# A change to a kernel

A Trainium2 kernel in raw Bass. Each change is traced through the code before it is run; then its result is given, and at the end why.

## The inputs

From the reference program:

~~~python
kernel_name = 'mk_decoder_postln_d1_seqx_r4_461b4e'
~~~

The reference program's inputs, by name, type and shape:

~~~text
x: float32 [8, 256, 256]
ctx_1024: float32 [8, 256, 256]
L0_attn_diff: float32 [4, 256, 256]
L0_attn_h_in_proj_w: float32 [1024, 256]
L0_attn_h_conv_w: float32 [512, 4]
L0_attn_h_conv_b: float32 [512]
L0_attn_h_x_proj_w: float32 [48, 512]
L0_attn_h_dt_proj_w: float32 [512, 16]
L0_attn_h_dt_proj_b: float32 [512]
L0_attn_h_A_log: float32 [512, 16]
L0_attn_h_D_param: float32 [512]
L0_attn_h_out_proj_w: float32 [256, 512]
L0_attn_d_in_proj_w: float32 [1024, 256]
L0_attn_d_conv_w: float32 [512, 4]
L0_attn_d_conv_b: float32 [512]
L0_attn_d_x_proj_w: float32 [48, 512]
L0_attn_d_dt_proj_w: float32 [512, 16]
L0_attn_d_dt_proj_b: float32 [512]
L0_attn_d_A_log: float32 [512, 16]
L0_attn_d_D_param: float32 [512]
L0_attn_d_out_proj_w: float32 [256, 512]
L0_xattn_Wq: float32 [256, 256]
L0_xattn_bq: float32 [256]
L0_xattn_Wk: float32 [256, 256]
L0_xattn_bk: float32 [256]
L0_xattn_Wv: float32 [256, 256]
L0_xattn_bv: float32 [256]
L0_xattn_Wo: float32 [256, 256]
L0_xattn_bo: float32 [256]
L0_xattn_W1: float32 [256, 1024]
L0_xattn_b1: float32 [1024]
L0_xattn_W2: float32 [1024, 256]
L0_xattn_b2: float32 [256]
L0_xattn_ln1_g: float32 [256]
L0_xattn_ln1_b: float32 [256]
L0_xattn_ln2_g: float32 [256]
L0_xattn_ln2_b: float32 [256]
L0_ffn_router_w: float32 [160, 256]
L0_ffn_expert_bias: float32 [160]
L0_ffn_w_gate: float32 [160, 128, 256]
L0_ffn_w_down: float32 [160, 256, 128]
L0_ffn_w_gate_shared: float32 [128, 256]
L0_ffn_w_down_shared: float32 [256, 128]
~~~

## The kernel

This version passes the check below. Parts that the changes do not touch are left out, as marked.

~~~python
import concourse.bass as bass
from concourse import mybir
from contextlib import ExitStack
import numpy as np
FP32 = mybir.dt.float32
BF16 = mybir.dt.bfloat16
I32 = mybir.dt.int32
U8 = mybir.dt.uint8
U32 = mybir.dt.uint32
ACT = mybir.ActivationFunctionType
ALU = mybir.AluOpType
AX = mybir.AxisListType
P = 128
NB, T, D = 8, 256, 256
# ... lines 15 to 20 left out
R = 16
# ... lines 22 to 30 left out
LEAD = 2
LEAD_I = 2
FF = 1024
KF = FF // P
NE, TOPK, INTER = 160, 8, 128
CAP = NT
NTILE = NT // P
NBLK = NT * TOPK // P + NE
BJ = NBLK // 3
LN_EPS = 1e-5
SCALE = 1.0 / 16.0
UNROLL = 8
TURNS = NBLK // UNROLL
SURE = NT * TOPK // P // UNROLL
# ... lines 45 to 50 stand in the diff
NOVER = NT * TOPK // (NEAR + 1)
ROWS_X = LIM + NOVER * REST
X_BYTES, W_BYTES = 4 * XW, 4 * P * (KD * INTER + D)
FAR = 1 << 20
TAKEN, PICKED = 3.0e38, 1.0e38
LIFT = 1 << 18
NY = 4
ROWS = ("bv", "bo", "ln1_g", "ln1_b", "b2", "ln2_g", "ln2_b")
def whole(t):
    return t[tuple(slice(None) for _ in t.shape)]
class Sig:
    def __init__(self, sem, per):
        self.sem, self.per = sem, per
    def at(self, b, c, due=False):
        v = b * self.per + c
        return (not isinstance(v, int) or v > 0) if due else v
def decoder_kernel(nc, a, out):
    ctx = ExitStack()
    with ctx:
# ... lines 70 to 73 left out
        def sig(name, per=1):
            return Sig(ctx.enter_context(nc.semaphore(name)), per)
# ... lines 76 to 78 left out
        yp_dram = nc.dram_tensor("yp_dram", (NT * TOPK, D), FP32, kind="Internal").ap()
# ... lines 80 to 109 left out
        pairs = sb("pairs", [P, NTILE * TOPK])
# ... lines 111 to 177 left out
        scat = sig("scat", 16 * QT * TOPK)
# ... lines 179 to 195 left out
        inf_all = sb("inf_all", [P, NI, SG, T])
# ... lines 197 to 201 left out
        fT = sb("fT", [P, KD, T])
# ... lines 203 to 219 left out
        key = sb("key", [P, QT, NE])
# ... lines 221 to 225 left out
        pairs_i = key[:, 0, 0:NTILE * TOPK].bitcast(I32)
        top = sb("top", [P, QT, TOPK])
        ti = sb("ti", [P, QT, TOPK], U32)
        pr = sb("pr", [P, QT, TOPK])
        psm = sb("psm", [P, QT])
        ad_f = sb("ad_f", [P, QT, TOPK])
        ad_i = [sb(f"ad_i{i}", [P, QT, TOPK], I32) for i in range(2)]
# ... lines 233 to 239 left out
        x2aT_6, x2aT_7, x2T_7 = du[0][:, 0:2, :], du[0][:, 2:4, :], du[0][:, 0:2, :]
        x2e_7 = th[:, :, :].rearrange("p c t -> p (c t)")[:, 0:QT * XW].rearrange("p (q w) -> p q w", q=QT)
        rows_of = {NB - 3: x2e[1], NB - 2: x2e[0], NB - 1: x2e_7}
# ... lines 243 to 261 left out
        L5, L6, L7 = NB - 3, NB - 2, NB - 1
# ... lines 263 to 266 left out
        RAW = {L5: QF, L6: PB, L7: PB}
        HOMED = {L5: DA1[1], L6: QA, L7: QA}
# ... lines 269 to 278 left out
        def front_sync(sp):
# ... lines 280 to 282 left out
            def x_load(b):
# ... lines 284 to 286 left out
                sp.dma_start(xt[:, :, :], a["xT"][:, :, bass.ts(b, T)]).then_inc(xt_in.sem, 16)
# ... lines 288 to 291 left out
            def bc_load(b, g):
# ... lines 293 to 299 left out
                sp.dma_start(bc[g][:, :, :, :].rearrange("p a n t -> p a (n t)"),
                             src.unsqueeze(0).broadcast_to([P, 2, SG * T])).then_inc(bc_in[g].sem, 16)
            def q_load(b):
# ... lines 303 to 305 left out
                sp.dma_start(ct[:, :, :], a["cT"][:, :, bass.ts(b, T)]).then_inc(q_in.sem, 16)
            def c_load(b):
# ... lines 308 to 312 left out
                sp.dma_start(x2a[:, :, :], a["c"][bass.ts(b, T), :].rearrange("(q p) d -> p q d", p=P)).then_inc(c_in.sem, 16)
            def residual_load(b, p):
# ... lines 315 to 317 left out
                sp.dma_start(x1[p][:, :, :], a["x"][bass.ts(b, T), :].rearrange("(q p) d -> p q d", p=P)).then_inc(res_in.sem, 16)
            def acc_store(b):
                sp.wait_ge(acc_d.sem, acc_d.at(b, 1))
                sp.sem_inc(tick, 1)
                sp.dma_start(acc_dram[bass.ts(b, T), :].rearrange("(q p) d -> p q d", p=P), acc[:, :, :]).then_inc(acc_st.sem, 16)
# ... lines 323 to 327 left out
            for i in range(7):
                sp.dma_start(rows[:, i, :], a[ROWS[i]].unsqueeze(0).broadcast_to([P, D])).then_inc(w_rest.sem, 16)
            sp.dma_start(b_r[:, :], a["b_r"].unsqueeze(0).broadcast_to([P, NE])).then_inc(w_rest.sem, 16)
# ... lines 331 to 350 left out
            def last_c_load():
                sp.wait_ge(decay_d.sem, decay_d.at(L6, NTAU))
                sp.sem_inc(tick, 1)
                sp.dma_start(x2a_7, a["c"][bass.ts(L7, T), :].rearrange("(q p) d -> p q d", p=P)).then_inc(c7_in.sem, 16)
# ... lines 355 to 358 left out
        def front_gpsimd(pool):
# ... lines 360 to 371 left out
            g.iota(pairs_i, pattern=[[P * TOPK, NTILE], [1, TOPK]], base=0, channel_multiplier=TOPK).then_inc(k_pool.sem, 1)
# ... lines 373 to 379 left out
            def inflow(b, p, t):
# ... lines 381 to 390 left out
                g.tensor_tensor(inf[(b * NTAU + t) % NI][:, :, :], bc[gr][:, 0, :, :],
                                du[p][:, c, :].unsqueeze(1).to_broadcast([P, SG, T]), ALU.mult).then_inc(inflow_d.sem, 1)
# ... lines 393 to 401 left out
            def row(i):
                return rows[:, i, :].unsqueeze(1).to_broadcast([P, QT, D])
# ... lines 404 to 429 left out
            def scatter(b, p, c):
# ... lines 431 to 433 left out
                q, k = c // TOPK, c % TOPK
                g.indirect_dma_start(xe_dram, bass.IndirectOffsetOnAxis(ap=ad_i[b % 2][:, q, k:k + 1], axis=0),
                                     x2e[p][:, q, :].bitcast(I32), None).then_inc(scat.sem, 16)
            def settle(b):
                pool.wait_ge(scat.sem, scat.at(b, 16 * QT * TOPK))
# ... lines 439 to 481 left out
            def last_scatter(b, c):
# ... lines 483 to 485 left out
                q, k = c // TOPK, c % TOPK
                g.indirect_dma_start(xe_dram, bass.IndirectOffsetOnAxis(ap=ad_of[b][:, q, k:k + 1], axis=0),
                                     rows_of[b][:, q, :].bitcast(I32), None).then_inc(scat.sem, 16)
# ... lines 489 to 502 left out
            def tail():
                base2_(L6)
                last_twice()
                for c in range(NSOON, QT * TOPK):
# ... lines 507 to 510 left out
                for c in range(QT * TOPK):
                    last_scatter(L5, c)
                    if c == 9:
                        last_base2()
                for c in range(QT * TOPK):
                    last_scatter(L6, c)
                for c in range(QT * TOPK):
# ... lines 518 to 521 left out
            pool.wait_ge(scat.sem, scat.at(NB - 1, 16 * QT * TOPK))
        def front_scalar(act):
# ... lines 524 to 576 left out
            def decay(b, p, t):
# ... lines 578 to 585 left out
                s.activation(da[:, :, 0:1], zeros[:, 0:SG].unsqueeze(2), ACT.Copy)
# ... lines 587 to 637 left out
            def chosen_exp(b):
                act.wait_ge(pick.sem, pick.at(b, 2))
                s.activation(pr[:, :, :], top[:, :, :], ACT.Exp, scale=-1.0).then_inc(lg_e.sem, 1)
            def clear_near(n):
                lo, hi = n * NE // 3, (n + 1) * NE // 3
                rows_ = xe_dram[0:LIM, :].rearrange("(e r) w -> r e w", e=NE)[0:P, lo:hi, :]
                s.dma_start(rows_, zeros[:, :].bitcast(I32).unsqueeze(1).to_broadcast([P, hi - lo, XW])).then_inc(blank.sem, 16)
            def clear_rest():
                rows_ = xe_dram[LIM:, :].rearrange("(e r) w -> r e w", e=NOVER)[0:P, :, :]
                s.dma_start(rows_, zeros[:, :].bitcast(I32).unsqueeze(1).to_broadcast([P, NOVER, XW])).then_inc(blank.sem, 16)
# ... lines 648 to 687 left out
            def turn(s, p):
                for t in range(NTAU):
# ... lines 690 to 703 left out
                    if exists(s - 3) and t == 1:
                        chosen_exp(s - 3)
                    if exists(s - 2):
# ... lines 707 to 709 left out
                        elif t == 2:
                            copy_out(s - 2, x2aT_f, QF, fT, x2aT_c)
# ... lines 712 to 752 left out
                    if exists(s - 2):
# ... lines 754 to 757 left out
                        elif t == 14:
                            copy_out(s - 2, x2T_f, QF, fT, x2T_c)
# ... lines 760 to 774 left out
            def root2(b, q):
                n2 = 2 * QT + (b - L6) * QT + q
                act.wait_ge(stat1[2].sem, stat1[2].at(L6, step23(b, q, 2)))
                s.activation(rs_l[:, n2:n2 + 1], mv_l[:, n2, 1:2], ACT.Sqrt, bias=eps_l).then_inc(root_d[2].sem, 1)
# ... lines 779 to 782 left out
            def last_shared(b):
                act.wait_ge(sh_f.sem, sh_f.at(b, 1))
                act.wait_ge(hs_d.sem, hs_d.at(b - 1, 1))
                s.activation(hth_l, Y[:, 0:T], ACT.Tanh, scale=0.5).then_inc(sh_c.sem, 1)
# ... lines 787 to 789 left out
            def ffn1_6(f):
                act.wait_ge(h_f.sem, h_f.at(L6, f + 1))
                for i in range(2):
                    c = 2 * f + i
                    ins = s.activation(hT[:, c, :], two(H6[f % 2])[:, i, :], ACT.Relu, bias=b_1[:, c:c + 1])
                ins.then_inc(h_c.sem, 1)
            def x2T6_out():
                act.wait_ge(x2T_f.sem, x2T_f.at(L6, 1))
                act.wait_ge(sh_f.sem, sh_f.at(L5, 1))
                s.activation(fT[:, :, :], two(QA), ACT.Copy).then_inc(x2T_c.sem, 1)
# ... lines 800 to 812 left out
                act.wait_ge(pT_f.sem, pT_f.at(L7, q + 1))
                s.activation(qT[:, :, rows_half(q)], two(A7[q][:, 0:T]), ACT.Copy).then_inc(pT_c.sem, 1)
            def x2aT7_out(q):
                act.wait_ge(x2aT_f.sem, x2aT_f.at(L7, q + 1))
                s.activation(x2aT_7[:, :, rows_half(q)], two(A7[q][:, 0:D]), ACT.Copy).then_inc(x2aT_c.sem, 1)
            def ffn1_7(q, h):
                act.wait_ge(ff_f.sem, ff_f.at(L6, 1))
                act.wait_ge(h_f.sem, h_f.at(L7, 2 * q + h + 1))
                for i in range(4):
                    c = 4 * h + i
                    ins = s.activation(hT[:, c, rows_half(q)], DA1[h][:, i * P:(i + 1) * P], ACT.Relu, bias=b_1[:, c:c + 1])
                ins.then_inc(h_c.sem, 1)
            def x2T7_out(q):
# ... lines 826 to 840 stand in the diff
                softmax7(1)
                pT7_out(0)
                pT7_out(1)
                ffn1_6(2)
                root1(0)
                root1(1)
# ... lines 847 to 855 stand in the diff
                ffn1_7(1, 0)
# ... lines 857 to 867 stand in the diff
                last_shared(L7)
            for s_ in range(FIRST_TURN, NB):
                turn(s_, s_ % 2)
            tail()
        def front_tensor(pe):
            mm, tr = nc.tensor.matmul, nc.tensor.transpose
            def in_proj(b, f):
                if f == 0:
                    pe.wait_ge(xt_in.sem, xt_in.at(b, 16))
                if f == 0:
                    if v_c.at(b - 2, 1, True):
                        pe.wait_ge(v_c.sem, v_c.at(b - 2, 1))
                    elif proj_c.at(b - 1, 8, True):
# ... lines 881 to 911 left out
            def sum_(b, t):
                gr, c = t % NG, t // NG
                if gr == 0:
                    if y_d.at(b, c, True):
                        pe.wait_ge(y_d.sem, y_d.at(b, c))
                pe.wait_ge(outflow_d.sem, outflow_d.at(b, t + 1))
                for n in range(SG):
                    ins = mm(Y[:, 0:T], ident[:, :], hb[t % NH][:, n, :],
                             start=gr == 0 and n == 0, stop=gr == NG - 1 and n == SG - 1, skip_group_check=True)
                ins.then_inc(sum_d.sem, 1)
# ... lines 922 to 1003 left out
            def ffn1(b, f):
# ... lines 1005 to 1008 left out
                for i in range(2):
                    c = 2 * f + i
                    for k in range(KD):
                        ins = mm(pair(QF)[:, i, :], w_1[:, k, c * P:(c + 1) * P], fT[:, k, :], start=k == 0, stop=k == KD - 1)
# ... lines 1013 to 1023 left out
            def router(b):
                pe.wait_ge(x2T_c.sem, x2T_c.at(b, 1))
                for q in range(QT):
                    for k in range(KD):
                        ins = mm(QF[:, q * NE:(q + 1) * NE], fT[:, k, q * P:(q + 1) * P], w_r[:, k, :], start=k == 0, stop=k == KD - 1)
                ins.then_inc(lg_f.sem, 1)
            def shared(b):
# ... lines 1031 to 1034 left out
                for k in range(KD):
                    ins = mm(QA[:, 0:T], ws_g[:, k, :], fT[:, k, :], start=k == 0, stop=k == KD - 1)
# ... lines 1037 to 1051 left out
            def crowded_rank(b):
                raw, homed = RAW[b], HOMED[b]
                total = raw[:, QT * NE:(QT + 1) * NE]
                if b == L5:
                    pe.wait_ge(lg_c.sem, lg_c.at(L5, 1))
                    pe.wait_ge(outflow_d.sem, outflow_d.at(L7, NTAU))
                    pe.wait_ge(k_tap.sem, 4)
                elif b == L6:
                    pe.wait_ge(stat1[2].sem, stat1[2].at(L6, step23(L6, 1, 0)))
                    pe.wait_ge(x2T_c.sem, x2T_c.at(L6, 1))
                else:
                    pe.wait_ge(cum_c.sem, cum_c.at(L6, 1))
                mm(homed[:, 0:NE], ident[:, :], home[:, :], start=True, stop=False)
                pe.wait_ge(mask_d.sem, mask_d.at(b, 1))
                pe.wait_ge(msum_d.sem, msum_d.at(b, 1))
                mm(total, ones[:, :], msk_b[:, 0, :], start=True, stop=False)
                mm(total, ones[:, :], msk_b[:, 1, :], start=False, stop=False)
                mm(total, ones[:, :], m_sum[:, :], start=False, stop=True)
                for q in range(QT):
                    at = slice(q * NE, (q + 1) * NE)
                    mm(raw[:, at], earlier[:, :], msk_b[:, q, :], start=True, stop=False)
                    for r in range(q):
                        mm(raw[:, at], ones[:, :], msk_b[:, r, :], start=False, stop=False)
                    ins = mm(raw[:, at], ones[:, :], m_sum[:, :], start=False, stop=True)
                ins.then_inc(cnt_f.sem, 1)
                for q in range(QT):
                    at = slice(q * NE, (q + 1) * NE)
                    if q > 0:
                        mm(homed[:, at], ident[:, :], home[:, :], start=True, stop=False)
                    mm(homed[:, at], lifted, msk_b[:, q, :], start=False, stop=False)
                    for r in range(q):
                        mm(homed[:, at], ones[:, :], msk_b[:, r, :], start=False, stop=False)
                    mm(homed[:, at], earlier[:, :], msk_b[:, q, :], start=False, stop=False)
                    ins = mm(homed[:, at], ones[:, :], m_sum[:, :], start=False, stop=True)
                ins.then_inc(cum_f.sem, 1)
# ... lines 1087 to 1122 left out
            def turn(s, p):
                for t in range(NTAU):
                    b, bp, tl = tile_at(s, p, t - LEAD)
                    if exists(b) and (tl % NG > 0 or t == 6) and t not in (1, 7):
                        sum_(b, tl)
                    if exists(b) and t == 0:
                        sum_(b, tl + 1)
# ... lines 1130 to 1162 left out
                    if exists(b) and t == 6:
                        sum_(b, tl + 1)
# ... lines 1165 to 1187 left out
                    if exists(b) and tl % NG == 0 and t != 6:
                        sum_(b, tl)
# ... lines 1190 to 1201 left out
            def x1T7(q):
                pe.wait_ge(stat1[0].sem, stat1[0].at(L7, step(q, 4)))
                turned7(q, x1[1], x1T_f)
# ... lines 1205 to 1215 left out
            def pT7(q):
                pe.wait_ge(p_d.sem, p_d.at(L7, q + 1))
                turned7(q, pe_, pT_f)
# ... lines 1219 to 1226 left out
            def ffn1_7(q, h):
                pe.wait_ge(x2aT_c.sem, x2aT_c.at(L7, q + 1))
                if q == 0:
                    pe.wait_ge(cum_c.sem, cum_c.at(L5, 1))
                else:
                    pe.wait_ge(h_c.sem, h_c.at(L7, h + 1))
                for i in range(4):
                    c = 4 * h + i
                    for k in range(KD):
                        ins = mm(DA1[h][:, i * P:(i + 1) * P], w_1[:, k, c * P:(c + 1) * P], x2aT_7[:, k, rows_half(q)], start=k == 0, stop=k == KD - 1)
                ins.then_inc(h_f.sem, 1)
# ... lines 1238 to 1245 left out
            def last_router(b, q):
                at = slice(q * NE, (q + 1) * NE)
                if q == 0:
                    if b == L6:
                        pe.wait_ge(cum_c.sem, cum_c.at(L5, 1))
                    else:
                        pe.wait_ge(pick.sem, pick.at(L6, 6))
                mm(QF[:, at], ident[:, :], b_r[:, :], start=True, stop=False)
                if b == L6:
                    pe.wait_ge(x2T_c.sem, x2T_c.at(L6, 1))
                else:
                    pe.wait_ge(x2T_c.sem, x2T_c.at(L7, q + 1))
                x2T_ = fT if b == L6 else x2T_7
                for k in range(KD):
                    ins = mm(QF[:, at], x2T_[:, k, rows_half(q)], w_r[:, k, :], start=False, stop=k == KD - 1)
                if q == QT - 1:
                    ins.then_inc(lg_c.sem, 1)
# ... lines 1263 to 1269 left out
            def ffn1_6(f):
                pe.wait_ge(x2aT_c.sem, x2aT_c.at(L6, 1))
                if f == 0:
                    pe.wait_ge(v_c.sem, v_c.at(L7, 1))
                elif f > 1:
                    pe.wait_ge(h_c.sem, h_c.at(L6, f - 1))
                for i in range(2):
                    c = 2 * f + i
                    for k in range(KD):
                        ins = mm(two(H6[f % 2])[:, i, :], w_1[:, k, c * P:(c + 1) * P], x2aT_6[:, k, :], start=k == 0, stop=k == KD - 1)
                ins.then_inc(h_f.sem, 1)
            def ffn2_6(q):
                pe.wait_ge(h_c.sem, h_c.at(L6, 4))
                for k in range(KF):
                    ins = mm(two(PB)[:, q, :], hT[:, k, rows_half(q)], w_2[:, k, :], start=k == 0, stop=k == KF - 1)
                if q == QT - 1:
                    ins.then_inc(ff_f.sem, 1)
# ... lines 1287 to 1292 left out
            def last_shared(b, src):
                if b == L5:
                    pe.wait_ge(y_d.sem, y_d.at(L7, NC))
                else:
                    pe.wait_ge(acc_d.sem, acc_d.at(b - 1, 1))
                if b == L7:
                    pe.wait_ge(x2T_c.sem, x2T_c.at(L7, QT))
                for k in range(KD):
                    ins = mm(Y[:, 0:T], ws_g[:, k, :], src[:, k, :], start=k == 0, stop=k == KD - 1)
                ins.then_inc(sh_f.sem, 1)
            def last_shared_out(b):
                pe.wait_ge(hs_d.sem, hs_d.at(b, 1))
                for q in range(QT):
# ... lines 1306 to 1338 stand in the diff
                ffn1_7(1, 0)
                ffn1_7(1, 1)
# ... lines 1341 to 1356 stand in the diff
                turn(s_, s_ % 2)
            tail()
        def front_vector(dve):
            v = nc.vector
            dve.wait_ge(w_mamba.sem, 16 * 8)
            dve.wait_ge(k_pool.sem, 16)
            v.tensor_copy(home[:, :], iota_i[0]).then_inc(k_conv.sem, 1)
            v.tensor_copy(slot0[:, :], iota_i[1]).then_inc(k_conv.sem, 1)
            v.tensor_copy(pairs[:, :], pairs_i).then_inc(k_conv.sem, 1)
            dve.wait_ge(k_conv.sem, 3)
            dve.sem_inc(ranked.sem, 1)
            dve.sem_inc(msum_d.sem, 1)
            dve.wait_ge(a_exp.sem, 1)
            v.tensor_scalar(a_neg[:, :, :], a_neg[:, :, :], -1.0, None, ALU.mult).then_inc(k_scaled.sem, 2)
# ... lines 1371 to 1401 left out
            def v_(b):
# ... lines 1403 to 1405 left out
                v.tensor_tensor(vv[:, :, :], pair(PB), rows[:, BV, :].unsqueeze(1).to_broadcast([P, QT, D]), ALU.add).then_inc(v_c.sem, 1)
# ... lines 1407 to 1447 left out
            def router(b):
                dve.wait_ge(lg_f.sem, lg_f.at(b, 1))
                v.tensor_tensor(key[:, :, :], QF[:, 0:QT * NE].rearrange("p (q e) -> p q e", q=QT),
                                b_r[:, :].unsqueeze(1).to_broadcast([P, QT, NE]), ALU.add).then_inc(lg_c.sem, 1)
# ... lines 1452 to 1460 left out
            def choose(b, lg):
                dve.wait_ge(lg_c.sem, lg_c.at(b, 1))
                dve.sem_inc(tick, 1)
                for q in range(QT):
                    v.max(top[:, q, :], lg[:, q, :]).then_inc(pick.sem, 1)
                for q in range(QT):
                    dve.wait_ge(pick.sem, pick.at(b, q + 1))
                    dve.sem_inc(tick, 1)
                    v.match_replace(rep[:, q, :], top[:, q, :], lg[:, q, :], TAKEN).then_inc(pick.sem, 1)
                dve.wait_ge(pick.sem, pick.at(b, 4))
                v.tensor_scalar(msk_b[:, :, :], rep[:, :, :], PICKED, None, ALU.is_ge).then_inc(mask_d.sem, 1)
            def weigh(b, rows_, lg):
                for q in range(QT):
                    v.max_index(ti[:, q, :], top[:, q, :], lg[:, q, :]).then_inc(pick.sem, 1)
                dve.wait_ge(pick.sem, pick.at(b, 6))
                v.tensor_copy(rows_[:, :, E0:E0 + TOPK], ti[:, :, :]).then_inc(pick.sem, 1)
                dve.wait_ge(lg_e.sem, lg_e.at(b, 1))
                v.tensor_scalar(pr[:, :, :], pr[:, :, :], 1.0, None, ALU.add).then_inc(pick.sem, 1)
                dve.wait_ge(pick.sem, pick.at(b, 8))
                v.reciprocal(pr[:, :, :], pr[:, :, :]).then_inc(pick.sem, 1)
                w8 = QT * TOPK
                v.tensor_copy(rows_[:, :, P0:], pairs[:, bass.ds(b * w8, w8)].rearrange("p (q k) -> p q k", q=QT)).then_inc(pick.sem, 1)
                dve.wait_ge(pick.sem, pick.at(b, 9))
                v.tensor_reduce(psm[:, :], pr[:, :, :], AX.X, ALU.add).then_inc(pick.sem, 1)
                dve.wait_ge(pick.sem, pick.at(b, 11))
                v.tensor_scalar(psm[:, :], psm[:, :], 1e-9, 0.4, ALU.add, ALU.mult).then_inc(pick.sem, 1)
                dve.wait_ge(pick.sem, pick.at(b, 12))
                v.reciprocal(psm[:, :], psm[:, :]).then_inc(pick.sem, 1)
                dve.wait_ge(pick.sem, pick.at(b, 13))
                v.tensor_tensor(rows_[:, :, G0:G0 + TOPK], pr[:, :, :],
                                psm[:, :].unsqueeze(2).to_broadcast([P, QT, TOPK]), ALU.mult).then_inc(pick.sem, 1)
            def lanes(b):
                dve.wait_ge(cum_f.sem, cum_f.at(b, 1))
                v.tensor_tensor(cum[:, :, :], QF[:, 0:QT * NE].rearrange("p (q e) -> p q e", q=QT),
                                home[:, :].unsqueeze(1).to_broadcast([P, QT, NE]), ALU.add).then_inc(cum_c.sem, 1)
# ... lines 1496 to 1509 left out
            def crowded_address(b):
                raw, homed = RAW[b], HOMED[b]
                total = raw[:, QT * NE:(QT + 1) * NE]
                n = b - L5
                if b == L5:
# ... lines 1515 to 1524 left out
                v.scalar_tensor_tensor(key[:, 0, :], grown, float(REST), slot0[:, :], ALU.mult, ALU.add).then_inc(far_d.sem, 1)
                dve.wait_ge(far_d.sem, 2 + 6 * n + 3)
                v.scalar_tensor_tensor(fresh, key[:, 0, :], used, fresh, ALU.add, ALU.mult).then_inc(far_d.sem, 1)
# ... lines 1528 to 1532 left out
                v.scalar_tensor_tensor(key[:, :, :], raw[:, 0:QT * NE].rearrange("p (q e) -> p q e", q=QT), float(NEAR),
                                       jump[:, :].unsqueeze(1).to_broadcast([P, QT, NE]), ALU.is_ge, ALU.mult).then_inc(far_d.sem, 1)
                dve.wait_ge(far_d.sem, 2 + 6 * n + 6)
                v.tensor_tensor(cum[:, :, :], homed[:, 0:QT * NE].rearrange("p (q e) -> p q e", q=QT), key[:, :, :], ALU.add).then_inc(cum_c.sem, 1)
# ... lines 1537 to 1541 left out
                if b < L7:
                    dve.wait_ge(addr.sem, addr.at(L5, 3 * n + 1))
                    v.tensor_tensor(m_sum[:, :], m_sum[:, :], msk_b[:, 1, :], ALU.add).then_inc(msum_d.sem, 1)
                dve.wait_ge(addr.sem, addr.at(L5, 3 * n + (3 if b < L7 else 2)))
# ... lines 1546 to 1549 left out
            def turn(s, p):
                for t in range(NTAU):
# ... lines 1552 to 1564 left out
                    if exists(s - 3):
                        if t == 0:
                            shared(s - 3)
                            choose(s - 3, key)
                        elif t == 1:
                            shared_out(s - 3, 1 - p)
                        elif t == 5:
                            weigh(s - 3, x2e[1 - p], key)
# ... lines 1573 to 1645 left out
            def ln23_last(b, qs):
                st, x2_, x1_ = stat1[2], rows_of[b][:, :, 0:D], x1[b % 2]
                slot2 = 2 * QT + (b - L6) * QT
                slot3 = slot2 + 2 * QT
                if b == L6:
                    dve.wait_ge(ff_f.sem, ff_f.at(L6, 1))
                    dve.wait_ge(aff1_d.sem, aff1_d.at(L6, 3))
                    dve.wait_ge(settled.sem, settled.at(L6 - 1, 1))
                    for q in qs:
                        v.tensor_tensor(x2_[:, q, :], two(PB)[:, q, :], base2[:, q, :], ALU.add).then_inc(st.sem, 1)
                else:
                    dve.wait_ge(aff1_d.sem, aff1_d.at(L7, 1))
                    dve.wait_ge(aff2_d.sem, aff2_d.at(L6, 1))
                    for q in qs:
                        dve.wait_ge(ff_f.sem, ff_f.at(L7, q + 1))
                        v.tensor_tensor(x2_[:, q, :], A7[q][:, 0:D], base2_7[:, q, :], ALU.add).then_inc(st.sem, 1)
                for q in qs:
                    dve.wait_ge(st.sem, st.at(L6, step23(b, q, 0)))
                    v.bn_stats(st_l[:, slot2 + q, :], x2_[:, q, :]).then_inc(st.sem, 1)
                for q in qs:
                    dve.wait_ge(st.sem, st.at(L6, step23(b, q, 1)))
                    v.bn_aggr(mv_l[:, slot2 + q, :], st_l[:, slot2 + q, :]).then_inc(st.sem, 1)
                for q in qs:
                    dve.wait_ge(st.sem, st.at(L6, step23(b, q, 2)))
                    v.scalar_tensor_tensor(x2_[:, q, :], x2_[:, q, :], mv_l[:, slot2 + q, 0:1], rows[:, G2, :],
                                           ALU.subtract, ALU.mult).then_inc(st.sem, 1)
                for q in qs:
                    dve.wait_ge(root_d[2].sem, root_d[2].at(L6, (b - L6) * QT + q + 1))
                    v.reciprocal(rs_l[:, slot2 + q:slot2 + q + 1], rs_l[:, slot2 + q:slot2 + q + 1]).then_inc(st.sem, 1)
                for q in qs:
                    dve.wait_ge(st.sem, st.at(L6, step23(b, q, 4)))
                    v.scalar_tensor_tensor(x2_[:, q, :], x2_[:, q, :], rs_l[:, slot2 + q:slot2 + q + 1], x1_[:, q, :],
                                           ALU.mult, ALU.add).then_inc(st.sem, 1)
                for q in qs:
                    dve.wait_ge(st.sem, st.at(L6, step23(b, q, 5)))
                    v.bn_stats(st_l[:, slot3 + q, :], x2_[:, q, :]).then_inc(st.sem, 1)
                for q in qs:
                    dve.wait_ge(st.sem, st.at(L6, step23(b, q, 6)))
                    v.bn_aggr(mv_l[:, slot3 + q, :], st_l[:, slot3 + q, :]).then_inc(st.sem, 1)
                for q in qs:
                    dve.wait_ge(root_d[3].sem, root_d[3].at(L6, (b - L6) * QT + q + 1))
                    v.reciprocal(rs_l[:, slot3 + q:slot3 + q + 1], rs_l[:, slot3 + q:slot3 + q + 1]).then_inc(st.sem, 1)
                for q in qs:
                    dve.wait_ge(st.sem, st.at(L6, step23(b, q, 8)))
                    v.tensor_scalar(x2_[:, q, :], x2_[:, q, :], mv_l[:, slot3 + q, 0:1], rs_l[:, slot3 + q:slot3 + q + 1],
                                    ALU.subtract, ALU.mult).then_inc(st.sem, 1)
            def last_shared(b):
                dve.wait_ge(sh_c.sem, sh_c.at(b, 1))
                v.scalar_tensor_tensor(hs[:, :], hth_l, 1.0, Y[:, 0:T], ALU.add, ALU.mult).then_inc(hs_d.sem, 1)
            def last_shared_out(b):
                dve.wait_ge(so_f.sem, so_f.at(b, 1))
                dve.wait_ge(acc_st.sem, acc_st.at(b - 1, 16))
                if b == L5:
                    dve.wait_ge(norm_d[3].sem, norm_d[3].at(b, 1))
                v.tensor_tensor(acc[:, :, :], pair(Y), rows_of[b][:, :, 0:D], ALU.add).then_inc(acc_d.sem, 1)
# ... lines 1701 to 1717 stand in the diff
                ln23_last(L7, (0,))
                last_shared(L6)
                ln23_last(L7, (1,))
                last_shared_out(L6)
                choose(L7, logits)
                weigh(L7, rows_of[L7], logits)
                last_shared(L7)
                crowded_address(L7)
                last_shared_out(L7)
            for s_ in range(FIRST_TURN, NB):
                turn(s_, s_ % 2)
            tail()
        tab_s = sig("tab_s")
        tab_w, tab_in, tabs_in, tab_d = sig("tab_w"), sig("tab_in"), sig("tabs_in"), sig("tab_d", 4)
        wt_in = [sig(f"wt_in{i}", 16) for i in range(UNROLL)]
        xg_in = [sig(f"xg_in{i}", 16) for i in range(UNROLL)]
        y_sc = [sig(f"y_sc{i}", 16) for i in range(UNROLL)]
# ... lines 1735 to 1741 stand in the diff
        u_flat = [t[:, :, :].rearrange("p c t -> p (c t)") for t in u]
        sz_flat = [t[:, :, :].rearrange("p c t -> p (c t)") for t in sz]
        junk2 = bc_flat[:, 0:15 * NE].rearrange("p (c e) -> p c e", e=NE)
        wide = iter(range(15 * NE, 19 * NE, NE))
        def per_expert(dt=FP32):
            at = next(wide)
            return bc_flat[:, at:at + NE].bitcast(dt)
        cnt_i, cntf, nblk, incl = per_expert(I32), per_expert(), per_expert(), per_expert()
        tab = bc_flat[:, 19 * NE:19 * NE + 3 * NBLK].bitcast(I32)
        blocks = iter(range(19 * NE + 3 * NBLK, 19 * NE + 6 * NBLK, NBLK))
        def per_block():
            at = next(blocks)
            return bc_flat[:, at:at + NBLK]
        tab_e, far, beyond = per_block(), per_block(), per_block()
# ... lines 1756 to 1767 left out
        wt = [hb_flat[:, i * (KD * INTER + D):(i + 1) * (KD * INTER + D)] for i in range(UNROLL)]
        xg_all = inf_flat[:, 0:UNROLL * XW].rearrange("p (s c) -> p s c", c=XW)
        xg_i = [xg_all[:, i, :].bitcast(I32) for i in range(UNROLL)]
        xg = [xg_all[:, i, :] for i in range(UNROLL)]
# ... lines 1772 to 1774 left out
        ys = [u_flat[i // 4][:, i % 4 * D:(i % 4 + 1) * D] for i in range(UNROLL)]
        same = sz_flat[0][:, 6 * P:6 * P + 64].rearrange("p (s k) -> p s k", k=TOPK)
        part = sz_flat[0][:, 6 * P + 64:7 * P + 64].rearrange("p (s a k) -> p s a k", a=2, k=TOPK)
# ... lines 1778 to 1796 left out
        def back(i, s, lag):
            return (i, s - lag) if s >= lag else (i - 1, s - lag + UNROLL)
        def experts_sync(sp):
# ... lines 1800 to 1802 left out
            sp.wait_ge(tab_w.sem, 32)
            sp.dma_start(tabs[:, :], way_dram.rearrange("j f -> (j f)").unsqueeze(0)).then_inc(tabs_in.sem, 16)
            sp.dma_start(tab[:, :], blk_dram.rearrange("f j -> (f j)").unsqueeze(0).broadcast_to([P, 3 * NBLK])).then_inc(tab_in.sem, 16)
            sp.wait_ge(tabs_in.sem, 16)
            rows_at = xe_dram.rearrange("r c -> (r c)").bitcast(U8)
            experts_at = a["w_moe"].rearrange("r c -> (r c)").bitcast(U8)
            def ways(i, h):
                _, got = nc.values_load_multi_w_load_instructions(
                    tabs[0:1, bass.ds((i * UNROLL + h * QUAD) * 2, QUAD * 2)], engines=[mybir.EngineType.SP],
                    min_val=0, max_val=(ROWS_X - P) * X_BYTES,
                    skip_runtime_bounds_check_because="the table holds byte offsets of blocks' rows and of experts' weights")
                return [(nc.s_assert_within(got[2 * q], 0, (ROWS_X - P) * X_BYTES,
                                            skip_runtime_bounds_check_because="the table holds rows where a block fits"),
                         nc.s_assert_within(got[2 * q + 1], 0, (NE - 1) * W_BYTES,
                                            skip_runtime_bounds_check_because="the copy is left out from NE on")) for q in range(QUAD)]
            def tokens(i, s_, r):
                if xgT_c.at(i - 1, s_ + 1, True):
                    sp.wait_ge(xgT_c.sem, xgT_c.at(i - 1, s_ + 1))
                sp.dma_start(xg_i[s_].bitcast(U8), rows_at[bass.ds(r, P * X_BYTES)].rearrange("(p c) -> p c", p=P)).then_inc(xg_in[s_].sem, 16)
            def weights(i, s_, w):
                if dn_f.at(i - 1, s_ + 1, True):
                    sp.wait_ge(dn_f.sem, dn_f.at(i - 1, s_ + 1))
                sp.dma_start(wt[s_].bitcast(U8), experts_at[bass.ds(w, W_BYTES)].rearrange("(p c) -> p c", p=P),
                             bounds_check="skip_entire_dma").then_inc(wt_in[s_].sem, 16)
            def body(i):
                for h in range(UNROLL // QUAD):
                    got = ways(i, h)
                    for q in range(QUAD):
                        tokens(i, h * QUAD + q, got[q][0])
                        weights(i, h * QUAD + q, got[q][1])
            for h in range(UNROLL // QUAD):
                for q, (r, w) in enumerate(ways(0, h)):
                    weights(0, h * QUAD + q, w)
            sp.wait_ge(scat.sem, scat.at(NB - 1, 16 * QT * TOPK))
            for h in range(UNROLL // QUAD):
                for q, (r, w) in enumerate(ways(0, h)):
                    tokens(0, h * QUAD + q, r)
            further_turns(sp, last, body)
            return last
        def experts_gpsimd(pool):
# ... lines 1843 to 1849 stand in the diff
                                     bounds_check=NT * TOPK - 1, oob_is_err=False).then_inc(y_sc[s_].sem, 16)
            def body(i):
                for s_ in range(UNROLL):
                    scatter(i, s_, i % 2)
            body(0)
            further_turns(pool, last, body)
        def experts_tensor(pe):
            mm = nc.tensor.matmul
            last = last_filled(pe)
            def turned(i, s_):
                pe.wait_ge(xg_in[s_].sem, xg_in[s_].at(i, 16))
                if xgT_c.at(i, s_ - 1, True):
                    pe.wait_ge(xgT_c.sem, xgT_c.at(i, s_ - 1))
                for k in range(KD):
                    ins = nc.tensor.transpose(XT[s_ % 2][:, k * P:(k + 1) * P], xg[s_][:, k * P:(k + 1) * P], ident[:, :])
                ins.then_inc(xgT_f.sem, 1)
            def up(i, s_):
                pe.wait_ge(xgT_c.sem, xgT_c.at(i, s_ + 1))
# ... lines 1868 to 1878 left out
            def body(i):
                first_turn = i == 0
                for s_ in range(UNROLL):
# ... lines 1882 to 1884 left out
                    if not (first_turn and s_ < 2):
                        down(*back(i, s_, 2))
            body(0)
            further_turns(pe, last, body)
            up(last, UNROLL - 1)
            down(last, UNROLL - 2)
            down(last, UNROLL - 1)
        def experts_scalar(act):
            s = nc.scalar
            last = last_filled(act)
            def silu(i, s_):
                act.wait_ge(up_f.sem, up_f.at(i, s_ + 1))
                if dn_f.at(i, s_ - 1, True):
# ... lines 1898 to 1904 stand in the diff
                s.activation(ys[s_][:, :], DN[s_ % 2][:, 0:D], ACT.Identity, scale=both[:, s_, 0:1]).then_inc(dn_c.sem, 1)
            def body(i):
                first_turn = i == 0
                for s_ in range(UNROLL):
                    if not (first_turn and s_ < 1):
                        silu(*back(i, s_, 1))
                    if not (first_turn and s_ < 2):
                        weighted(*back(i, s_, 2))
            body(0)
            further_turns(act, last, body)
            silu(last, UNROLL - 1)
            weighted(last, UNROLL - 2)
            weighted(last, UNROLL - 1)
        def experts_vector(dve):
# ... lines 1919 to 1924 left out
            dve.wait_ge(cnt_f.sem, NB - L5)
# ... lines 1926 to 1930 left out
            v.tensor_scalar(col_i[:, :], jn_i[:, :], UNROLL - 1, None, ALU.bitwise_and)
# ... lines 1932 to 1950 left out
            for c in range(3):
                v.scalar_tensor_tensor(junk2[0:BJ, 6 + c, :], home[0:BJ, :], blk_h[:, c:c + 1], cntf[0:BJ, :], ALU.is_equal, ALU.mult,
                                       accum_out=blk_n[:, c:c + 1])
            for c in range(3):
                v.scalar_tensor_tensor(junk2[0:BJ, 12 + c, :], home[0:BJ, :], blk_h[:, c:c + 1], jump[0:BJ, :], ALU.is_equal, ALU.mult,
# ... lines 1956 to 1976 left out
            link(v.tensor_scalar(way[:, :, 1], blk_w[:, :], float(W_BYTES), None, ALU.mult))
            assert steps[0] == TAB_DONE and UNROLL == 1 << 3 and P == 1 << 7
            last = last_filled(dve)
            dve.wait_ge(tab_in.sem, 16)
            v.tensor_copy(tab_e[:, :], tab[:, 0:NBLK]).then_inc(tab_d.sem, 1)
            v.tensor_scalar(far[:, :], tab[:, NBLK:2 * NBLK], row_f[:, 0:1], float(FAR), ALU.is_gt, ALU.mult).then_inc(tab_d.sem, 1)
            v.tensor_scalar(beyond[:, :], tab[:, 2 * NBLK:], row_f[:, 0:1], float(FAR), ALU.is_le, ALU.mult).then_inc(tab_d.sem, 1)
            dve.wait_ge(tab_d.sem, 3)
            v.tensor_tensor(far[:, :], far[:, :], beyond[:, :], ALU.add).then_inc(tab_d.sem, 1)
            dve.wait_ge(tab_d.sem, 4)
            def turned(i, s_):
                dve.wait_ge(xgT_f.sem, xgT_f.at(i, s_ + 1))
                if up_f.at(i, s_ - 1, True):
# ... lines 1990 to 2015 stand in the diff
        out_st = [sig(f"out_st{i}", 16) for i in range(2)]
        fold_d, sum_f = sig("fold_d"), sig("sum_f")
        mom = sig("mom", 2)
        var_d, std_d, rstd_d, fin_d = sig("var_d"), sig("std_d"), sig("rstd_d"), sig("fin_d")
        half = TOPK // 2 * D
        Y8 = [bc_flat[:, i * TOPK * D:(i + 1) * TOPK * D] for i in range(NY)]
        ac = [inf_flat[:, i * D:(i + 1) * D] for i in range(NY)]
        ot = [inf_flat[:, (NY + i) * D:(NY + i + 1) * D] for i in range(2)]
        bs, bm, vr, sd, rd = [[sz_flat[1][:, n * 16 + i * 8:n * 16 + i * 8 + w] for i in range(2)] for n, w in enumerate((6, 2, 1, 1, 1))]
        S = [PB, QA, QF]
        def combine_sync(sp, last):
            sp.wait_ge(acc_st.sem, acc_st.at(NB - 1, 16))
            for s_ in range(UNROLL):
                sp.wait_ge(y_sc[s_].sem, y_sc[s_].at(last, 16))
                sp.sem_inc(tick, 1)
            def load(t):
# ... lines 2032 to 2034 left out
                sp.dma_start(Y8[i][:, :], yp_dram[t * P * TOPK:(t + 1) * P * TOPK, :].rearrange("(p k) d -> p (k d)", p=P)).then_inc(y_in[i].sem, 16)
# ... lines 2036 to 2045 left out
        def combine_tensor(pe):
            for t in range(NTILE):
# ... lines 2048 to 2053 left out
                for k in range(TOPK // 2):
# ... lines 2055 to 2151 left out
~~~

## The check

Each version is built for the chip and then run in the instruction-level simulator with its race detector on. The run must end, and the outputs must be finite and agree with the reference within bounds. A version can fail by a data race, a semaphore race, a deadlock, NaN or inf, wrong values, a read of memory that it has not written, or a refusal by the build. The simulator fills memory that was never written with NaN and refuses most reads of bytes that still belong to an earlier tile.

## Change 1, to the kernel above

~~~diff
--- before.py
+++ after.py
@@ -45,6 +45,7 @@
 XW = D + 3 * TOPK
 E0, G0, P0 = D, D + TOPK, D + 2 * TOPK
 QUAD = 4
+PAIR = 2
 NEAR = 11 * P
 REST = CAP - NEAR
 LIM = NE * NEAR
@@ -826,15 +827,15 @@
                 act.wait_ge(x2T_f.sem, x2T_f.at(L7, q + 1))
                 s.activation(x2T_7[:, :, rows_half(q)], two(A7[q][:, 0:D]), ACT.Copy).then_inc(x2T_c.sem, 1)
             def tail():
+                chosen_exp(L5)
                 last_eps()
                 ffn1_6(0)
-                chosen_exp(L5)
                 root0(0)
                 root0(1)
                 last_shared(L5)
                 x1T7_out(0)
+                ffn1_6(1)
                 x1T7_out(1)
-                ffn1_6(1)
                 q7_out(0)
                 q7_out(1)
                 softmax7(0)
@@ -847,9 +848,9 @@
                 ffn1_6(3)
                 x2aT7_out(0)
                 x2aT7_out(1)
+                ffn1_7(0, 0)
                 root2(L6, 0)
                 root2(L6, 1)
-                ffn1_7(0, 0)
                 ffn1_7(0, 1)
                 root3(L6, 0)
                 root3(L6, 1)
@@ -857,11 +858,11 @@
                 x2T6_out()
                 ffn1_7(1, 1)
                 chosen_exp(L6)
-                last_shared(L6)
                 root2(L7, 0)
                 root3(L7, 0)
+                last_shared(L6)
+                root2(L7, 1)
                 x2T7_out(0)
-                root2(L7, 1)
                 root3(L7, 1)
                 x2T7_out(1)
                 chosen_exp(L7)
@@ -1306,33 +1307,33 @@
                     ins = mm(pair(Y)[:, q, :], hs[:, q * P:(q + 1) * P], ws_d[:, :], start=True, stop=True)
                 ins.then_inc(so_f.sem, 1)
             def tail():
+                sum_(L7, 14)
                 x2aT6()
-                sum_(L7, 14)
                 out7(0)
+                sum_(L7, 15)
                 out7(1)
-                sum_(L7, 15)
+                ffn1_6(0)
                 out7(2)
-                ffn1_6(0)
                 out7(3)
+                ffn1_6(1)
                 last_shared(L5, fT)
+                x1T7(0)
                 crowded_rank(L5)
-                ffn1_6(1)
-                x1T7(0)
                 x1T7(1)
                 q7(0)
                 q7(1)
                 scores7(0)
                 scores7(1)
+                pT7(0)
                 ffn1_6(2)
-                pT7(0)
                 pT7(1)
                 merge7(0)
                 merge7(1)
                 ffn1_6(3)
                 last_shared_out(L5)
+                ffn2_6(0)
                 x2aT7(0)
                 x2aT7(1)
-                ffn2_6(0)
                 ffn2_6(1)
                 ffn1_7(0, 0)
                 ffn1_7(0, 1)
@@ -1341,16 +1342,16 @@
                 x2T6()
                 last_router(L6, 0)
                 last_router(L6, 1)
+                crowded_rank(L6)
+                last_shared(L6, fT)
                 ffn2_7(0)
-                crowded_rank(L6)
                 ffn2_7(1)
-                last_shared(L6, fT)
                 last_shared_out(L6)
                 x2T7(0)
+                last_router(L7, 0)
                 x2T7(1)
-                last_router(L7, 0)
+                last_shared(L7, x2T_7)
                 last_router(L7, 1)
-                last_shared(L7, x2T_7)
                 crowded_rank(L7)
                 last_shared_out(L7)
             for s_ in range(FIRST_TURN, NB):
@@ -1701,17 +1702,17 @@
             def tail():
                 logits = QF[:, 0:QT * NE].rearrange("p (q e) -> p q e", q=QT)
                 router(L5)
+                choose(L5, key)
                 y(L7, 1, 3)
-                choose(L5, key)
+                weigh(L5, rows_of[L5], key)
                 ln0_last()
                 last_shared(L5)
-                weigh(L5, rows_of[L5], key)
                 softmax_last(0)
                 softmax_last(1)
                 crowded_address(L5)
                 ln1_last()
+                ln23_last(L6, (0, 1))
                 last_shared_out(L5)
-                ln23_last(L6, (0, 1))
                 choose(L6, logits)
                 weigh(L6, rows_of[L6], logits)
                 crowded_address(L6)
@@ -1735,7 +1736,7 @@
         xgT_f, xgT_c = sig("xgT_f", UNROLL), sig("xgT_c", UNROLL)
         up_f, up_c = sig("up_f", UNROLL), sig("up_c", UNROLL)
         dn_f, dn_c = sig("dn_f", UNROLL), sig("dn_c", UNROLL)
-        look_d, gt_d, pid_d = sig("look_d", 2 * UNROLL // QUAD), sig("gt_d", UNROLL // QUAD), sig("pid_d", UNROLL // QUAD)
+        look_d, gt_d, pid_d = sig("look_d", 2 * UNROLL // PAIR), sig("gt_d", UNROLL // PAIR), sig("pid_d", UNROLL // PAIR)
         bc_flat = bc_all[:, :, :].rearrange("p g c -> p (g c)")
         inf_flat = inf_all[:, :, :, :].rearrange("p i n t -> p (i n t)")
         hb_flat = hb_all[:, :, :, :].rearrange("p i n t -> p (i n t)")
@@ -1843,7 +1844,7 @@
             g = nc.gpsimd
             last = last_filled(pool)
             def scatter(i, s_, half):
-                pool.wait_ge(pid_d.sem, pid_d.at(i, s_ // QUAD + 1))
+                pool.wait_ge(pid_d.sem, pid_d.at(i, s_ // PAIR + 1))
                 pool.wait_ge(dn_c.sem, dn_c.at(i, s_ + 1))
                 pool.sem_inc(tick, 1)
                 g.indirect_dma_start(yp_dram, bass.IndirectOffsetOnAxis(ap=pid[:, half * UNROLL + s_:half * UNROLL + s_ + 1], axis=0), ys[s_][:, :], None,
@@ -1898,7 +1899,7 @@
                     act.wait_ge(dn_f.sem, dn_f.at(i, s_ - 1))
                 s.activation(h1[s_ % 2][:, :], UP[s_ % 2][:, 0:P], ACT.Silu).then_inc(up_c.sem, 1)
             def weighted(i, s_):
-                act.wait_ge(gt_d.sem, gt_d.at(i, s_ // QUAD + 1))
+                act.wait_ge(gt_d.sem, gt_d.at(i, s_ // PAIR + 1))
                 act.wait_ge(dn_f.sem, dn_f.at(i, s_ + 1))
                 if y_sc[s_].at(i - 1, 16, True):
                     act.wait_ge(y_sc[s_].sem, y_sc[s_].at(i - 1, 16))
@@ -1990,26 +1991,26 @@
                     dve.wait_ge(up_f.sem, up_f.at(i, s_ - 1))
                 v.tensor_copy(xgT[s_ % 2][:, :, :], XT[s_ % 2][:, 0:KD * P].rearrange("p (k t) -> p k t", k=KD)).then_inc(xgT_c.sem, 1)
             def look_up(i, h, half):
-                lo, hi = h * QUAD, (h + 1) * QUAD
-                at = bass.ds(i * UNROLL + lo, QUAD)
+                lo, hi = h * PAIR, (h + 1) * PAIR
+                at = bass.ds(i * UNROLL + lo, PAIR)
                 for s_ in range(lo, hi):
                     dve.wait_ge(xg_in[s_].sem, xg_in[s_].at(i, 16))
                 if dn_c.at(i - 1, hi, True):
                     dve.wait_ge(dn_c.sem, dn_c.at(i - 1, hi))
                 v.tensor_tensor(same[:, lo:hi, :], xg_f[:, lo:hi, E0:E0 + TOPK],
-                                tab_e[:, at].unsqueeze(2).to_broadcast([P, QUAD, TOPK]), ALU.is_equal).then_inc(look_d.sem, 1)
+                                tab_e[:, at].unsqueeze(2).to_broadcast([P, PAIR, TOPK]), ALU.is_equal).then_inc(look_d.sem, 1)
                 dve.wait_ge(look_d.sem, look_d.at(i, 2 * h + 1))
                 v.tensor_tensor(part[:, lo:hi, :, :], xg_f[:, lo:hi, G0:].rearrange("p s (a k) -> p s a k", a=2),
-                                same[:, lo:hi, :].unsqueeze(2).to_broadcast([P, QUAD, 2, TOPK]), ALU.mult).then_inc(look_d.sem, 1)
+                                same[:, lo:hi, :].unsqueeze(2).to_broadcast([P, PAIR, 2, TOPK]), ALU.mult).then_inc(look_d.sem, 1)
                 dve.wait_ge(look_d.sem, look_d.at(i, 2 * h + 2))
                 v.tensor_reduce(both[:, lo:hi, :], part[:, lo:hi, :, :], AX.X, ALU.add).then_inc(gt_d.sem, 1)
                 dve.wait_ge(gt_d.sem, gt_d.at(i, h + 1))
                 v.tensor_tensor(pid[:, half * UNROLL + lo:half * UNROLL + hi], both[:, lo:hi, 1], far[:, at], ALU.add).then_inc(pid_d.sem, 1)
             def body(i):
                 for s_ in range(UNROLL):
-                    if s_ % QUAD == 0:
-                        look_up(i, s_ // QUAD, i % 2)
                     turned(i, s_)
+                    if s_ % PAIR == PAIR - 1:
+                        look_up(i, s_ // PAIR, i % 2)
             body(0)
             further_turns(dve, last, body)
         y_in = [sig(f"y_in{i}", 32) for i in range(NY)]
~~~

### Trace

**1. The diff, hunk by hunk.**
- `PAIR = 2` is added beside `QUAD = 4`.
- Scalar `tail()`: `chosen_exp(L5)`, `ffn1_6(1)`, `ffn1_7(0, 0)`, `last_shared(L6)` and `root2(L7, 1)` change place. They touch `pr`, `hT`, `hth_l` and `rs_l`.
- Tensor `tail()`: `sum_`, `ffn1_6(0)` and `(1)`, `x1T7(0)`, `crowded_rank(L5)` and `(L6)`, `pT7(0)`, `ffn2_6(0)`, `last_shared(L6)` and `(L7)`, and `last_router(L7, 0)` move. They touch banks Y, QF, PB, QA, A7, H6 and DA1.
- Vector `tail()`: `choose(L5)` and `weigh(L5)` go earlier, and `ln23_last(L6)` goes before `last_shared_out(L5)`.
- `look_d`, `gt_d`, `pid_d`: the per-turn counts become 8, 4 and 4.
- gpsimd `scatter` and scalar `weighted` index by `s_ // PAIR + 1`.
- `look_up` works on two slots, and in `body` it now follows `turned`.

**2. Scalar tail.** Does `chosen_exp(L5)` as first call block the queue? It waits `pick.at(L5, 2)`, raised by the two `v.max` of `choose(L5)`, now second on VectorE. `choose` waits only `lg_c` and `pick`, with `router(L5)` just before it, so no scalar tail call is needed first. `last_shared(L6)` now follows `root3(L7, 0)`. That root needs `ln23_last(L7, (0,))`, which VectorE runs before its own `last_shared(L6)`. `root2(L7, 1)` still comes after the VectorE part that needs `sh_c`, and scalar raises `sh_c` just before it. No cycle appears.

**3. Tensor tail, first half.** `ffn1_6(1)` has no wait of its own but the one on `x2aT_c` before it writes its bank, and it loses the waits in `last_shared(L5)` and `crowded_rank(L5)` that used to precede it. `sum_(L7, 15)` still waits `outflow_d.at(L7, 16)` ahead of it. The definitions of H6 and `out7` are left out, so that bank's last reader cannot be named here. `x1T7(0)` before `crowded_rank(L5)` waits for `ln0_last`, which needs `root0`. On scalar that follows `ffn1_6(0)`, already issued on TensorE.

**4. PB under `ffn2_6(0)`.** It now precedes `x2aT7`. It waits `h_c.at(L6, 4)`, raised by scalar `ffn1_6(3)`, which stands after `root1(0)` and `root1(1)` in the scalar queue. The earlier scalar evacuations and the first-moment readers of ln1 therefore lie before it. Nothing printed shows a lost ordering.

**5. Tensor tail, second half.** `crowded_rank(L6)` carries its own waits: `stat1[2]` at `step23(L6, 1, 0)` for PB, `x2T_c` for QA, and `mask_d`. `last_shared(L6)` waits `acc_d.at(L5, 1)`, and VectorE raises that before `choose(L6)`. `last_router(L7, 0)` finishes its QF group with `stop` before `last_router(L7, 1)` starts another at columns 160–319. The Trainium skill's PSUM page says that `first_mm` clears bits and not data, so the finished columns survive. `last_shared(L7)` between them writes Y after `acc_d.at(L6, 1)`, and `last_shared_out(L6)` on VectorE does not wait for the logits.

**6. Vector tail.** `ln23_last(L6)` before `last_shared_out(L5)`: can it wait on `acc_d(L5)`? Its printed waits are `ff_f`, `aff1_d`, `settled`, `stat1[2]` and the roots. TensorE reaches `ffn2_6(1)` without waiting on `acc_d`. It writes `rows_of[L6]` = `x2e[0]`, while the later add reads `x2e[1]`. The counters `stat1[2]`, `root_d`, `h_c` and `pick` keep their increment order.

**7. PAIR counts.** In turn i, h runs 0..3. `look_d.at(i, 2h+1)` and `2h+2` give 1,2 … 7,8 of 8. `gt_d.at(i, h+1)` gives 1..4 of 4. Consumers use `s_ // 2 + 1`: slot 0 gives 1, slot 5 gives 3, slot 7 gives 4. Shapes are `[P, 2, 8]` for `same`, `[P, 2, 2, 8]` for `part` and `[P, 2]` for `pid`. All agree.

**8. Deadlock from look-up after `turned`?** For h = 0, VectorE runs `turned(i,0)`, `turned(i,1)`, `look_up(i,0)`. Scalar `weighted(i,0)` comes after `silu(i,1)`, so it needs `xgT_c(i,2)` anyway. For h = 3, `dn_c.at(i-1, 8)` comes from `weighted(i-1,7)`, done at scalar `s_` = 1 of body i. No cycle.

**9. Who may overwrite the gathered rows while `look_up` reads them?** `look_up` reads `xg_f[:, lo:hi, E0:E0 + TOPK]` and `xg_f[:, lo:hi, G0:]`. The line defining `xg_f` is left out. The waits `dve.wait_ge(xg_in[s_].sem, xg_in[s_].at(i, 16))` just before the reads mark it as the landed rows of `xg_all`. The refill is `sp.dma_start(xg_i[s_].bitcast(U8), ...)` in `tokens`, full width `XW`, guarded only by `sp.wait_ge(xgT_c.sem, xgT_c.at(i - 1, s_ + 1))`.

Before the change, `look_up` for slots 0–3 stood ahead of `turned(i, 0)`. Its reads of `xg` were finished by the `look_d` waits before the copy that raises `xgT_c`. That order made `xgT_c` cover the look-up too.

Now take turn 0. `turned(0,0)` raises `xgT_c` to 1. SP in body(1) meets `tokens(1, 0)`: `xgT_c.at(0, 1)` = 1, so it may pass. The DMA may write slot 0, columns 0..279, E0 = 256 onward included. VectorE is meanwhile still at `turned(0,1)`, waiting `xgT_f.at(0, 2)`, and `look_up(0,0)` has not read slot 0.

Does another wait close it? SP's earlier calls are the `weights` and `tokens` of turn 0 and `ways`. None waits on `look_d`, `gt_d`, `pid_d` or `dn_c`. `weights(1, 0)` waits `dn_f`, which precedes the gate multiplication and follows `tokens(1, 0)` in any case.

**10. The odd slots and later turns.** Slot 1 is open as well: `xgT_c` = 2 is raised by the copy in `turned(0,1)`, and the look-up follows it with no wait from SP. A middle pair, slots 4 and 5, has the same form at values 5 and 6. SURE = 16 turns (2048·8/128/8) guarantees refills. Only the last turn's slots are never refilled.

**11. Could it be a semaphore race first?** The late `xg_in` wait is already met: TensorE waited on it before `xgT_f`, and `turned` waited on that. The defect is in the data bytes.

**12. Weighing.** The tail reorderings show no certain fault, though some lines there are left out. The refill of `xg_i[s_]` against `look_up`'s reads is unordered on every schedule, so the race detector should report it. Wrong gates or row numbers would be a later consequence. The forecast is a data race.

Verdict before the run: it fails with a data race (chance of passing: 4 in 100).

### Result

The version failed with a data race.

~~~text
RaceCondition: Single-core race (core 0)
READ(inf_all) without proper synchronization with prior op WRITE(inf_all) that updates xg_in0 to 32, but this READ only waited on xg_in0 >= 16. The prior op is SDMA packets on HWDGE queue of SP (qSPDynamicHW) engines 0,1,2,3,4,5,6,7,8,9,10,11,12,13,14,15 (#129 on engine 0).
Prior Instruction I-453 :  SP DMACopy wait:S[xgT_c]>=1 out=[dt.uint8@inf_all_set:[[12288, 128], [1, 1120]], R64[SP_bcreg0_lo:SP_bcreg0_hi]] in=[dt.uint8@xe_dram_set:R[SP_tmp_load_bc_all_435][[1120, 128], [1, 1120]], R64[SP_bcreg0_lo:SP_bcreg0_hi]] queue=qSPDynamicHW mode=Copy oob_is_err=True cce_op=AluOpType.bypass single_packet=False ant_dge_precooked=True  update:S[xg_in0]+=16
Current Instruction I-17661 : DVE TensorTensor wait:S[xg_in1]>=16 out=[dt.float32@sz0_set+768:[[1024, 128], [1, 16]]] in=[dt.float32@inf_all_set+256:[[3072, 128], [280, 2], [1, 8]], dt.float32@bc_all_set+3904:[[8192, 128], [1, 2], [0, 8]]] op=AluOpType.is_equal  update:S[look_d]++1
~~~

## Trying a fix

Step 9 found it: I-453, with `xgT_c`>=1, lifts `xg_in0` to 32 while I-17661 reads `inf_all_set+256`; its printed wait is `xg_in1`>=16. Each refill must also follow its pair's second `look_d` increment. Waiting in `tokens` covers every slot and keeps `look_up` after `turned`.

~~~diff
--- before.py
+++ after.py
@@ -1820,4 +1820,6 @@
                 if xgT_c.at(i - 1, s_ + 1, True):
                     sp.wait_ge(xgT_c.sem, xgT_c.at(i - 1, s_ + 1))
+                if look_d.at(i - 1, 2 * (s_ // PAIR) + 2, True):
+                    sp.wait_ge(look_d.sem, look_d.at(i - 1, 2 * (s_ // PAIR) + 2))
                 sp.dma_start(xg_i[s_].bitcast(U8), rows_at[bass.ds(r, P * X_BYTES)].rearrange("(p c) -> p c", p=P)).then_inc(xg_in[s_].sem, 16)
             def weights(i, s_, w):
~~~

The count `2 * (s_ // PAIR) + 2` of the previous turn covers both reads of the gathered pair; for turn 0 it is at most 0 and is skipped. No cycle appears: SP has issued all of the previous turn before it waits. The risks are a left-out detail of `further_turns` and a fault in the combine phase that the race hid. These look small, so a pass is likely. Chance of passing: 89 in 100.

The patched version passed the check.

The run confirms that the added wait leaves no race that the simulator reports, and that no deadlock or second fault that the check reports lay behind it; the patched version was not run on a chip. The patch cures the fault and keeps the late `look_up`. It gives up refilling an even slot before its odd partner has been looked up. By the code, the retained `xgT_c` wait is redundant for the slot's bytes, since `look_up` follows both `turned` calls, whose `xgT_f` waits cover the transposes. No hunk was tested alone.

## Why change 1 failed

The deciding rule comes from the code: a refill must wait for every reader of the slot, not only for the transposes. Before the change, VectorE's `look_d` waits finished both reads before the copy that raises `xgT_c`, so that one count stood for every reader. The Trainium skill's overview calls unsynchronised concurrent access a real hazard, so a chip could read turn 1's rows; not run.

The trace in hindsight. Step 9 decided it and holds; step 10's slot 1 follows from the same code, though the message names only slot 0's refill. Recounted, the 280 columns, the counts 8, 4 and 4 and the 16 sure turns hold. The patched version keeps the tail reorderings, so its pass settles the doubts of steps 2 to 6 under the simulator. Steps 3 and 4 rested partly on left-out lines (`H6`, `out7`, the ln1 readers), and step 9's claim about SP's earlier waits on the unprinted `further_turns`.

To carry over. When a read of a recycled buffer is moved behind the instruction whose semaphore frees that buffer, check that the refill's wait still comes after every reader, not only after the one that raises the semaphore.
